# A change to a kernel

A Trainium2 kernel in raw Bass. Each change is traced through the code before it is run; then its result is given, and at the end why.

## The inputs

From the reference program:

~~~python
kernel_name = 'mk_seq_preln_d1_jaxref_r8_34bab7'
~~~

The reference program's inputs, by name, type and shape:

~~~text
L0_attn_x: float32 [2, 2048, 128]
L0_attn_in_W: float32 [128, 128]
L0_attn_in_b: float32 [128]
L0_attn_log_dt: float32 [128]
L0_attn_C: float32 [128, 32, 2]
L0_attn_log_A_real: float32 [128, 32]
L0_attn_A_imag: float32 [128, 32]
L0_attn_D_skip: float32 [128]
L0_attn_glu_W: float32 [256, 128]
L0_attn_glu_b: float32 [256]
L0_attn_out_W: float32 [128, 128]
L0_attn_out_b: float32 [128]
L0_ffn_router_w: float32 [128, 14]
L0_ffn_rms_w: float32 [14, 128]
L0_ffn_w1: float32 [14, 128, 256]
L0_ffn_w2: float32 [14, 256, 128]
L0_ffn_rms_w_s: float32 [2, 128]
L0_ffn_w1_s: float32 [2, 128, 256]
L0_ffn_w2_s: float32 [2, 256, 128]
~~~

## The kernel

This version passes the check below. Parts that the changes do not touch are left out, as marked.

~~~python
from contextlib import ExitStack
import numpy as np
import concourse.bass as bass
from concourse import mybir
F32 = mybir.dt.float32
U32 = mybir.dt.uint32
ALU = mybir.AluOpType
ACT = mybir.ActivationFunctionType
AX = mybir.AxisListType
P = 128
LN_EPS = 1e-5
RMS_EPS = 1.1920929e-07
# ... lines 13 to 19 left out
def build_kernel(nc, x, in_w, in_b, log_dt, c_par, log_a, a_imag, d_skip, glu_w, glu_b,
                 out_w, out_b, router_w, rms_w, w1, w2, rms_ws, w1s, w2s, out):
    B, L, D = x.shape
    N = a_imag.shape[1]
    NT = B * L // P
    NC = L // P
    NPAIR = D // 2
    NG, HG = 4, D // 4
    PG = HG // 2
# ... lines 29 to 41 left out
    ROW = D + 2
    NOWHERE = 1 << 20
    CH = NT // 4
# ... lines 45 to 48 left out
    HALF = NC // 2
    assert SH_FIRST + SH_LOOP * LOOPS == NT
    assert (NBLK - STEP) % UNROLL == 0 and (B, L, D, N) == (2, 2048, 128, 32) and (E, ES, HID) == (14, 2, 256)
    ctx = ExitStack()
    with ctx:
        def sb(name, shape, dt=F32):
            return ctx.enter_context(nc.sbuf_tensor(name, shape, dt))
        def sem(name):
            return ctx.enter_context(nc.semaphore(name))
        bank = [ctx.enter_context(nc.psum_tensor(f"bank{i}", [P, 512], F32)) for i in range(8)]
        x_sb = sb("x_sb", [P, NT, D])
        xn = sb("xn", [P, NT, D])
        xnT = sb("xnT", [P, 2, 512])
        u = sb("u", [P, D, NT])
        v1 = sb("v1", [P, D, 2, N])
# ... lines 64 to 71 stand in the diff
        rnd = area[:, 12288:13312]
# ... lines 73 to 81 stand in the diff
        y_sb = xn
        w1_sb = v1_flat[:, 4096:8192].rearrange("p (e m) -> p e m", e=EA)
        w2_sb = v1_flat[:, 0:4096].rearrange("p (e c d) -> p e c d", e=EA, c=HC)
        h0T = v2_flat[:, 0:4096]
        yT = v2_flat[:, 4096:5120].rearrange("p (z m) -> p z m", z=2)
        aT = v2_flat[:, 5120:6144].rearrange("p (z m) -> p z m", z=2)
        sg = v2_flat[:, 6144:7168].rearrange("p (z m) -> p z m", z=2)
        ga = v2_flat[:, 7168:8192].rearrange("p (z m) -> p z m", z=2)
        hx = area[:, 0:NT * 2 * ROW].rearrange("p (i k c) -> p i k c", i=NT, k=2)
# ... lines 91 to 97 left out
        which = u_flat[:, 960:960 + 8 * TILES].bitcast(U32).rearrange("p (i n) -> p i n", i=TILES)
        esum, bsum = [u_flat[0:1, 1024 + 128 * i:1024 + 128 * i + LOADS] for i in range(2)]
        xs = area[:, NT * 2 * ROW:NT * 2 * ROW + UNROLL * ROW].rearrange("p (z c) -> p z c", z=UNROLL)
        xsT = area[:, 9880:10264].rearrange("p (z c) -> p z c", z=3)
        act_sb = area[:, 10264:11032].rearrange("p (z c) -> p z c", z=3)
        yb = area[:, 11032:11032 + STEP * D].rearrange("p (z c) -> p z c", z=STEP)
        ysh = area[:, 11800:12824].rearrange("p (z e m) -> p z e m", z=2, e=ES * HC)
        wc = v2_flat[:, 5120:8192].rearrange("p (z w c) -> p z w c", z=STEP, w=2)
        yl = area[:, 0:8192].rearrange("p (i m) -> p i m", i=NT)
        ident = sb("ident", [P, P])
# ... lines 108 to 118 stand in the diff
        z33 = sb("z33", [P, N + 1])
        r33 = sb("r33", [P, N + 1])
# ... lines 121 to 134 left out
        den = sb("den", [P, N])
        t = [sb(f"t{i}", [P, N]) for i in range(8)]
# ... lines 137 to 147 stand in the diff
        roots = sb("roots", [P, CH, 2, 4])
        shift = sb("shift", [P, CH, 4])
        glubh = sb("glubh", [P, 1])
        rs0 = sb("rs0", [P, NT])
        rs1 = sb("rs1", [P, NT])
        rstd = sb("rstd", [P, NT])
        nmr = sb("nmr", [P, NT])
        rs2 = sb("rs2", [P, NT])
        rs1p = sb("rs1p", [P, NT])
# ... lines 157 to 171 left out
        pos = sb("pos", [P, 2, NT], U32)
        etab = sb("etab", [P, NBLK + STEP], U32)
        btab = sb("btab", [P, LOADS], U32)
        ptab = sb("ptab", [P, E], U32)
# ... lines 176 to 182 stand in the diff
        b_in = sem("b_in")
        const_ready = sem("const_ready")
        pool_step = sem("pool_step")
        dve_step = sem("dve_step")
# ... lines 187 to 189 left out
        abb_in = [sem(f"abb_in{g}") for g in range(NG)]
        abb_used = sem("abb_used")
        turns_ready = sem("turns_ready")
        psin_ready = sem("psin_ready")
# ... lines 194 to 202 stand in the diff
        xnT_ready = sem("xnT_ready")
        u_ps = sem("u_ps")
        u_ready = sem("u_ready")
        r0_ready = sem("r0_ready")
        mag_ready = sem("mag_ready")
# ... lines 208 to 217 stand in the diff
        lw_act = sem("lw_act")
        cbig_ready = sem("cbig_ready")
        cbig_zero = sem("cbig_zero")
        k_ps = sem("k_ps")
        k_ready = sem("k_ready")
        kp_out = [sem(f"kp_out{g}") for g in range(NG)]
# ... lines 224 to 232 stand in the diff
        y_ps = sem("y_ps")
        yq_ready = sem("yq_ready")
# ... lines 235 to 241 left out
        rms_ready = sem("rms_ready")
# ... lines 243 to 285 left out
        def table_product(engine, g, r):
            return engine.tensor_tensor(v1[:, g * HG:(g + 1) * HG, r], mag[:, g].rearrange("p (h n) -> p h n", h=HG),
                                        trig[g][:, r].rearrange("p (h n) -> p h n", h=HG), ALU.mult)
        def weigh_states(engine, link, b, lo, hi):
            c = slice(NC * b + lo, NC * b + hi)
            shape = [P, 2, NX, hi - lo]
            engine.tensor_tensor(mul1[:, :, :, c], lw[:, 1:3, :].unsqueeze(3).broadcast_to(shape), st[:, :, :, c], ALU.mult)
            link(engine.tensor_tensor(mul2[:, :, :, c], lw[:, 5, :].unsqueeze(1).unsqueeze(3).broadcast_to(shape),
                                      st[:, ::-1, :, c], ALU.mult))
            return engine.tensor_tensor(mul1[:, :, :, c], mul1[:, :, :, c], mul2[:, :, :, c], ALU.add)
        def state_copy(k, r, b, lo, hi):
            m, e = k // 2, k % 2
            return (s_bd[64 * e + 32 * r:64 * e + 32 * r + 32, m::2, e, NC * b + lo + 1:NC * b + hi + 1],
                    mul1[32 * k:32 * k + 32, r, :, NC * b + lo:NC * b + hi])
# ... lines 300 to 303 left out
        def _(sp):
# ... lines 305 to 308 left out
            def load_x(g):
                sp.dma_start(x_sb[:, 8 * g:8 * g + 8, :], x_tok[:, 8 * g:8 * g + 8, :]).then_inc(x_in[g], 16)
# ... lines 311 to 313 left out
            sp.dma_start(ab_dram.ap(), ab[:].rearrange("p a n -> p (a n)")).then_inc(ab_out, 16)
            sp.wait_ge(ab_out, 16)
# ... lines 316 to 337 stand in the diff
            sp.dma_start(w1_sb[:, 0:E], w1.rearrange("e p m -> p e m")).then_inc(ew_in, 16)
            sp.dma_start(w1_sb[:, E:EA], w1s.rearrange("e p m -> p e m")).then_inc(ew_in, 16)
# ... lines 340 to 345 left out
            for e in range(E):
                r = sp.value_load(ptab[0:1, e:e + 1], min_val=0, max_val=(NULL - 1) * P)
                sp.dma_start(xs_dram.ap()[bass.ds(r, P), :], xinit[:]).then_inc(pads_out, 16)
            sp.wait_ge(pads_out, 16 * (E + 1))
            xs_rows = xs_dram.ap().rearrange("(b p) c -> p b c", p=P)
            def load_rows(n, z0, routed=None):
                _, places = nc.values_load_multi_w_load_instructions(
                    btab[0:1, bass.ds(n, 4)], engines=[mybir.EngineType.SP], min_val=0, max_val=NULL)
                if routed is not None:
                    sp.wait_ge(rows_out, routed)
                for z, r in enumerate(places, z0):
                    sp.dma_start(xs[:, z, :], xs_rows[:, bass.ds(r, 1), :]
                                 .rearrange("p b c -> p (b c)")).then_inc(xs_in[z], 16)
            for z in range(0, UNROLL, 4):
                load_rows(z, z, 16 * 2 * NT if z == 0 else None)
# ... lines 361 to 370 left out
            for c in range(CH):
                rows = slice(4 * c, 4 * c + 4)
                sp.wait_ge(sum_ready, c + 1)
                sp.dma_start(out_tok[:, rows], x_sb[:, rows]).then_inc(out_done, 16)
# ... lines 375 to 378 left out
        def _(pool):
            g_ = nc.gpsimd
            steps = [0]
            def link(ins):
                steps[0] += 1
                ins.then_inc(pool_step, 1)
                pool.wait_ge(pool_step, steps[0])
            link(g_.memset(ident[:], 0.0))
            link(g_.affine_select(out=ident[:], in_=ident[:], compare_op=ALU.not_equal, fill=1.0,
                                  base=0, pattern=[[-1, P]], channel_multiplier=1))
            link(g_.memset(exch[:], 0.0))
            link(g_.affine_select(out=exch[:], in_=exch[:], compare_op=ALU.not_equal, fill=1.0,
                                  base=-(P - 1), pattern=[[1, P]], channel_multiplier=1))
# ... lines 392 to 406 stand in the diff
            link(ts(em[:], ey[:], 1.0 / FACT[9], None, ALU.mult))
            for k in (8, 7, 6, 5, 4, 3, 2, 1):
# ... lines 409 to 424 left out
            tt(er[:], er[:], tS[:], ALU.subtract)
# ... lines 426 to 429 left out
            link(tt(gr[:], gr[:], tmp[:], ALU.subtract))
# ... lines 431 to 440 left out
            link(tt(cb[:], cb[:], tmp[:], ALU.subtract))
            ts(q2[:, 0, :], er[:], 2.0, None, ALU.mult)
            link(ts(q2[:, 1, :], cb[:], -2.0, None, ALU.mult))
            tt(er[:], q2[:, 0, :], lr[:], ALU.mult)
            tt(tS[:], q2[:, 1, :], li[:], ALU.mult)
            tt(cb[:], q2[:, 0, :], li[:], ALU.mult)
            link(tt(tmp[:], q2[:, 1, :], lr[:], ALU.mult))
            tt(q1[:, 2, :], er[:], tS[:], ALU.add)
            tt(q1[:, 3, :], cb[:], tmp[:], ALU.subtract)
# ... lines 450 to 457 stand in the diff
            g_.iota(iota_e[:], pattern=[[1, E]], base=0, channel_multiplier=0, allow_small_or_imprecise_dtypes=True)
            g_.iota(region[:], pattern=[[RB * P, E]], base=0, channel_multiplier=0,
# ... lines 460 to 469 stand in the diff
                g_.tensor_tensor(x_sb[:, rows], x_sb[:, rows], outb_bc[:].unsqueeze(1).broadcast_to([P, 8, D]),
                                 ALU.add).then_inc(r0_ready, 1)
            pool.wait_ge(yq_ps, 8)
            ids = hx[:, :, :, D:D + 1].bitcast(U32).rearrange("p i k o -> p i (k o)")
            g_.iota(ids, pattern=[[2, NT], [1, 2]], base=0, channel_multiplier=2 * NT).then_inc(ids_ready, 1)
            pool.wait_ge(t0_ps, NG)
            g_.iota(seen[:, :, 0], pattern=[[RB, E]], base=0, channel_multiplier=0, allow_small_or_imprecise_dtypes=True)
            link(g_.memset(first, 1.0))
            g_.memset(first[:, :, 0:1], 0.0).then_inc(iota_ready, 1)
            pool.wait_ge(ids_ready, 1)
            for c in range(CH):
                pool.wait_ge(hx_ready, c + 1)
                pool.wait_ge(pos_ready, c + 1)
                for i in range(TILES * c, TILES * c + TILES):
                    for k in range(2):
                        pool.indirect_dma_start(out=xs_dram.ap(), out_offset=bass.IndirectOffsetOnAxis(ap=pos[:, k, i:i + 1], axis=0),
# ... lines 486 to 488 left out
            def send_block(z):
                pool.indirect_dma_start(out=y_dram.ap(), out_offset=bass.IndirectOffsetOnAxis(ap=ybi[:, z:z + 1].bitcast(U32), axis=0),
# ... lines 491 to 495 left out
            with pool.Fori(0, LOOPS) as it:
                for z in range(UNROLL):
                    pool.wait_ge(yb_ready, it * UNROLL + (STEP + z + 1 + 2))
                    g_.sem_inc(pool_turn, 1)
                    send_block(z % STEP)
        @block.vector
        def _(dve):
            v = nc.vector
            steps = [0]
            def link(ins):
# ... lines 506 to 511 stand in the diff
            link(v.tensor_scalar(q33[:], z33[:], -(MAGIC + 127.0), None, ALU.add))
            link(v.scalar_tensor_tensor(out=r33[:], in0=q33[:], scalar=-LN2_HI, in1=p33[:], op0=ALU.mult, op1=ALU.add))
# ... lines 514 to 522 left out
            v.engine_nop().then_inc(ab_ready, 1)
# ... lines 524 to 527 left out
            link(v.tensor_tensor(fr[:], fr[:], frq[:], ALU.subtract))
# ... lines 529 to 533 left out
            def ln_stats(g):
                dve.wait_ge(x_in[g], 16)
# ... lines 536 to 547 stand in the diff
                link(v.scalar_tensor_tensor(out=y0, in0=y1, scalar=1.68191391, in1=y0, op0=ALU.add, op1=ALU.mult))
                link(v.tensor_tensor(y1, ve[:], y0, ALU.mult))
                link(v.tensor_tensor(y1, y1, y0, ALU.mult))
                link(v.tensor_scalar(y2, y1, 0.375, -1.25, ALU.mult, ALU.add))
                link(v.tensor_tensor(y2, y2, y1, ALU.mult))
                link(v.scalar_tensor_tensor(out=rstd[:], in0=y2, scalar=1.875, in1=y0, op0=ALU.add, op1=ALU.mult))
# ... lines 554 to 564 stand in the diff
                    dve.wait_ge(mag_ready, g - 1)
                f = abb[g][:, :, N:2 * N]
                rv = rnd.rearrange("p (h n) -> p h n", h=HG)
                arg = trig[g][:, 1].rearrange("p (h n) -> p h n", h=HG)
                link(v.tensor_scalar(rv, f, srow[:, 0:1], MAGIC, ALU.mult, ALU.add))
                link(v.tensor_scalar(rnd, rnd, -MAGIC, None, ALU.add))
                ins = v.scalar_tensor_tensor(out=arg, in0=f, scalar=srow[:, 0:1], in1=rv,
                                             op0=ALU.mult, op1=ALU.subtract)
                link(ins)
                v.tensor_scalar(trig[g][:, 0].bitcast(U32), trig[g][:, 1].bitcast(U32), 0x7FFFFFFF, None,
                                ALU.bitwise_and).then_inc(arg_ready, 1)
# ... lines 576 to 648 stand in the diff
            li_b = lw[:, 3:5, :].unsqueeze(3).broadcast_to([P, 2, NX, B])
            for j in range(1, NC - 1):
# ... lines 651 to 656 left out
                if j == HALF - 1:
                    for b in range(B):
                        weigh_states(v, link, b, 0, HALF).then_inc(mul_ready, 1)
# ... lines 660 to 666 stand in the diff
                        dst, src = state_copy(k, r, b, HALF, NC - 1)
                        last = v.tensor_copy(dst, src)
# ... lines 669 to 679 left out
            def over_experts(a):
                return a.unsqueeze(2).broadcast_to([P, TILES, E])
            after, nb, cnb, wgt = [x_[:] for x_ in e14]
# ... lines 683 to 686 left out
            def need(step):
                dve.wait_ge(dve_step, step)
            def chunk_step(c, r):
                norm, routes = c < CH, 0 <= r < CH
                if norm:
                    k = slice(TILES * c, TILES * c + TILES)
                    src, y0, tmp, root = vars2[:, c], root0[:, c], roott[:, c], roots[:, c]
# ... lines 694 to 710 left out
                if norm:
# ... lines 712 to 715 left out
                    v.engine_nop().then_inc(x2_ready, 1)
                if routes:
# ... lines 718 to 720 left out
                    v.tensor_tensor(lgm, lg, over_experts(best[:, :, 0]), ALU.subtract).then_inc(lg_ready, 1)
# ... lines 722 to 794 left out
                if routes:
                    need(a)
                    v.tensor_tensor(hx[:, kr, 1, D + 1], hx[:, kr, 0, D + 1], e2[:], ALU.mult).then_inc(pos_ready, 1)
# ... lines 798 to 807 left out
            def add_shared(u_, from_bank):
                dve.wait_ge(so_ps, u_ + 1)
                row = x_sb[:, bass.ds(u_, 1), :].rearrange("p i d -> p (i d)")
                v.tensor_tensor(row, bank[from_bank][:, 0:D], row, ALU.add).then_inc(so_added, 1)
# ... lines 812 to 830 left out
            v.engine_nop().then_inc(btab_ready, 1)
            dve.wait_ge(o_ps, CH)
            v.engine_nop().then_inc(yb_ready, 2)
            def fetch_weights(at, z):
                r = dve.value_load(etab[0:1, bass.ds(at, 1)], min_val=0, max_val=(E - 1) * HID)
                v.tensor_copy(wc[:, z % STEP], v1_flat.rearrange("p (w m) -> p w m", w=2)[:, :, bass.ds(r, HID)]).then_inc(wc_ready, 1)
# ... lines 837 to 842 left out
            def finish_block(n, z):
# ... lines 844 to 846 left out
                v.tensor_copy(ybi[:, z:z + 1].bitcast(U32), xs[:, row, D:D + 1].bitcast(U32))
                v.tensor_scalar(yb[:, z], bank[4 + z % 2][:, 0:D], xs[:, row, D + 1:D + 2], None,
# ... lines 849 to 858 left out
            for c in range(CH):
                rows = slice(4 * c, 4 * c + 4)
                dve.wait_ge(y_in[c], 16)
                link(v.tensor_tensor(x_sb[:, rows], x_sb[:, rows], yl[:, rows, 0:D], ALU.add))
                v.tensor_tensor(x_sb[:, rows], x_sb[:, rows], yl[:, rows, D:2 * D], ALU.add).then_inc(sum_ready, 1)
        @block.scalar
        def _(act):
            a = nc.scalar
            steps = [0]
            def link(ins):
                steps[0] += 1
                ins.then_inc(act_step, 1)
                act.wait_ge(act_step, steps[0])
            act.dma_start(wnat[:, 0, :], in_w).then_inc(w_in, 16)
            act.dma_start(wnat[:, 1:3, :], glu_w.rearrange("(c p) h -> p c h", p=P)).then_inc(w_in, 16)
            act.dma_start(wnat[:, 3, :], out_w).then_inc(w_in, 16)
            act.dma_start(inb_bc[:], in_b.partition_broadcast(P)).then_inc(b_in, 16)
            act.dma_start(outb_bc[:], out_b.partition_broadcast(P)).then_inc(b_in, 16)
            act.dma_start(glub[:], glu_b.rearrange("(c p) -> p c", p=P), allow_slow_non_contiguous=True).then_inc(b_in, 16)
# ... lines 878 to 884 stand in the diff
                    act.wait_ge(u_ps, i - 1)
                a.copy(xnT[:, i % 2, :], bank[i % 2][:]).then_inc(xnT_ready, 1)
            act.wait_ge(const_ready, 1)
            act.wait_ge(ab_ready, 1)
            a.activation(mag128[:], ab[:, 0, :], ACT.Exp, scale=float(P))
            act.wait_ge(wT_ps, 1)
            a.copy(wT[:, 0:3].rearrange("p c m -> p (c m)"), bank[4][:, 0:3 * P])
            a.activation(wT[:, 3], bank[4][:, 3 * P:4 * P], ACT.Copy, scale=0.5).then_inc(wT_ready, 1)
            a.copy(rmsT[:], bank[5][:, 0:EA]).then_inc(rms_ready, 1)
            def magnitude(g):
                act.wait_ge(abb_in[g], 16)
                a.activation(mag[:, g].rearrange("p (h n) -> p h n", h=HG), abb[g][:, :, 0:N], ACT.Exp,
                             scale=srow[:, 0:1]).then_inc(mag_ready, 1)
            def sines(g):
                act.wait_ge(arg_ready, g + 1)
# ... lines 900 to 975 stand in the diff
                    for r in range(2):
                        dst, src = state_copy(k, r, b, HALF, NC - 1)
                        last = a.copy(dst, src)
            last.then_inc(sbd_act, 1)
            act.wait_ge(t0_ps, NG)
            def gelu(i):
                act.wait_ge(y_ps, i + 1)
                a.activation(yq[:, 512 * i:512 * i + 512], bank[i][:], ACT.Gelu).then_inc(yq_ready, 1)
            gelu(0)
            for i in range(0, 8, 2):
# ... lines 986 to 989 left out
                a.copy(y_tiles(i), bank[i][:].rearrange("p (x k c) -> p c x k", x=4, k=4)).then_inc(y_ready, 1)
            def copy_yT(c):
# ... lines 992 to 994 left out
                a.copy(yT[:, c % 2], bank[0][:]).then_inc(yT_ready, 1)
            def gate_glu(c):
# ... lines 997 to 999 left out
                a.activation(ga[:, c % 2], bank[2][:], ACT.Identity, bias=glub[:, 0:1]).then_inc(ga_ready, 1)
                a.activation(sg[:, c % 2], bank[3][:], ACT.Tanh, bias=glubh[:], scale=0.5).then_inc(sg_ready, 1)
            def normalise(c):
                act.wait_ge(scale_ready, c + 1)
                k = slice(4 * c, 4 * c + 4)
                for i in range(4):
                    last = a.activation(hx[:, 4 * c + i, 0, 0:D], x_sb[:, 4 * c + i, :], ACT.Identity,
                                        bias=shift[:, c, i:i + 1], scale=roots[:, c, 0, i:i + 1])
                last.then_inc(h0_ready, 1)
                act.wait_ge(h0_ready, c + 1)
                a.copy(hx[:, k, 1, 0:D], hx[:, k, 0, 0:D]).then_inc(hx_ready, 1)
            def copy_h0T(c):
                act.wait_ge(hT_ps, c + 1)
                a.copy(h0T[:, 512 * c:512 * c + 512], bank[5][:]).then_inc(hT_ready, 1)
# ... lines 1014 to 1048 left out
            def copy_xsT(n, z):
                act.wait_ge(xt_ps, n + 1)
                act.wait_ge(hid_ps, n + 1)
                a.copy(xsT[:, z % 3], bank[z % 2][:, 0:P]).then_inc(xt_ready, 1)
# ... lines 1053 to 1076 left out
                act.dma_start(yl[:, rows], y_tok[:, rows]).then_inc(y_in[c], 16)
        @block.tensor
        def _(pe):
# ... lines 1080 to 1122 stand in the diff
                    last.then_inc(v2_ps, 1)
# ... lines 1124 to 1175 stand in the diff
                last.then_inc(t0_ps, 1)
            pe.wait_ge(sbd_act, 1)
            pe.wait_ge(sbd_dve, 1)
            def read_states(i):
                for p in range(8 * i, 8 * i + 8):
                    m, x_ = p % 2, p // 2
                    last = mm(bank[i][64 * m:64 * m + 64, P * (x_ % 4):P * (x_ % 4) + P],
                              s_bd[:, p].rearrange("p e c -> p (e c)"), v2[:, p, :],
                              start=False, stop=(x_ % 4 == 3), skip_group_check=True)
                last.then_inc(y_ps, 1)
            def turn_gelu(i):
                pe.wait_ge(yq_ready, i + 1)
                for q in range(4):
                    last = tr(bank[i][:, P * q:P * q + P], yq[:, 512 * i + P * q:512 * i + P * q + P], ident[:])
# ... lines 1190 to 1197 left out
            def turn_y(c):
                if c:
                    pe.wait_ge(yT_ready, c)
                for q in range(4):
                    last = tr(bank[0][:, P * q:P * q + P], y_sb[:, 4 * c + q, :], ident[:])
                last.then_inc(yT_ps, 1)
            def glu_products(c):
# ... lines 1205 to 1209 left out
                mm(bank[3][:], wT[:, 2, :], yT[:, c % 2], start=True, stop=True).then_inc(ag_ps, 1)
# ... lines 1211 to 1232 left out
            def count_routes(c):
# ... lines 1234 to 1238 left out
                mm(here, ones[:], upto[:, :, 0:TILES].rearrange("p e i -> p i e"), start=False, stop=True).then_inc(rank_ps, 1)
# ... lines 1240 to 1256 left out
            mm(bank[1][:, 0:E], ones[:], upto[:, :, TILES], start=True, stop=True).then_inc(count_ps, 1)
# ... lines 1258 to 1282 left out
            def turn_rows(n, loads, z):
                pe.wait_ge(xs_in[z % UNROLL], loads)
                pe.wait_ge(xt_ready, n + 1)
                tr(bank[z % 2][:, 0:P], xs[:, z % UNROLL, 0:D], ident[:]).then_inc(xt_ps, 1)
# ... lines 1287 to 1337 left out
~~~

## The check

Each version is built for the chip and then run in the instruction-level simulator with its race detector on. The run must end, and the outputs must be finite and agree with the reference within bounds. A version can fail by a data race, a semaphore race, a deadlock, NaN or inf, wrong values, a read of memory that it has not written, or a refusal by the build. The simulator fills memory that was never written with NaN and refuses most reads of bytes that still belong to an earlier tile.

## Change 1, to the kernel above

~~~diff
--- before.py
+++ after.py
@@ -64,8 +64,9 @@
         v2 = sb("v2", [P, NPAIR, P])
         area = sb("area", [P, 13312])
         v2_flat = v2[:].rearrange("p q s -> p (q s)")
+        xn_flat = xn[:].rearrange("p i d -> p (i d)")
         abb = [a_.rearrange("p (h c) -> p h c", h=HG) for a_ in
-               (area[:, 0:2048], area[:, 2048:4096], v2_flat[:, 3584:5632], v2_flat[:, 5632:7680])]
+               (area[:, 0:2048], area[:, 2048:4096], xn_flat[:, 0:2048], xn_flat[:, 2048:4096])]
         mag = area[:, 4096:8192].rearrange("p (g m) -> p g m", g=NG)
         trig = [t_.rearrange("p (r m) -> p r m", r=2) for t_ in
                 (area[:, 8192:10240], area[:, 10240:12288], area[:, 0:2048], area[:, 2048:4096])]
@@ -73,9 +74,8 @@
         s_bd = area[:, 8192:12288].rearrange("p (q e c) -> p q e c", q=NPAIR, e=2)
         st = sb("st", [P, 2, NX, NT])
         v1_flat = v1[:].rearrange("p h r n -> p (h r n)")
-        xn_flat = xn[:].rearrange("p i d -> p (i d)")
         hank = [h_.rearrange("p (h t) -> p h t", h=HG)
-                for h_ in (area[:, 0:4096], area[:, 4096:8192], xn_flat, v1_flat[:, 4096:8192])]
+                for h_ in (xn_flat, area[:, 0:4096], area[:, 4096:8192], v1_flat[:, 4096:8192])]
         yq = area[:, 0:4096]
         mul1 = v1_flat[:, 0:2048].rearrange("p (r x t) -> p r x t", r=2, x=NX)
         mul2 = v1_flat[:, 2048:4096].rearrange("p (r x t) -> p r x t", r=2, x=NX)
@@ -108,11 +108,11 @@
         exch = sb("exch", [P, P])
         srow = sb("srow", [P, 1])
         halfpi = sb("halfpi", [P, 1])
-        mhalf = sb("mhalf", [P, NT])
+        zero = sb("zero", [P, 1])
         inb_bc = sb("inb_bc", [P, D])
         outb_bc = sb("outb_bc", [P, D])
         glub = sb("glub", [P, 2])
-        dskip = sb("dskip", [HG, NG])
+        dskip = sb("dskip", [P, NG])
         wnat = v2[:, NPAIR - 4:NPAIR, :]
         wT = sb("wT", [P, 4, P])
         p33 = sb("p33", [P, N + 1])
@@ -137,11 +137,13 @@
         q1 = sb("q1", [P, 4, N])
         q2 = sb("q2", [P, 2, N])
         lw = sb("lw", [P, 6, NX])
-        cbig = sb("cbig", [P, NG, 512])
-        ksb = sb("ksb", [HG, NG, 256])
+        cbig = sb("cbig", [P, NPAIR, 32])
+        ksb = sb("ksb", [P, NG, 256])
         stats = sb("stats", [P, NT, 6])
         mv = sb("mv", [P, NT, 2])
         ve = sb("ve", [P, NT])
+        wsum = sb("wsum", [P, 1])
+        rstdr = sb("rstdr", [P, NT])
         vars2 = sb("vars2", [P, CH, 2, 4])
         root0 = sb("root0", [P, CH, 2, 4])
         roott = sb("roott", [P, CH, 2, 4])
@@ -176,7 +178,7 @@
         xs_dram = nc.dram_tensor("xs_dram", [NROW, ROW], F32, kind="Internal")
         y_dram = nc.dram_tensor("y_dram", [ROUTES, D], F32, kind="Internal")
         ab_dram = nc.dram_tensor("ab_dram", [D, 2 * N], F32, kind="Internal")
-        kp_dram = nc.dram_tensor("kp_dram", [D, 256], F32, kind="Internal")
+        kp_dram = nc.dram_tensor("kp_dram", [NG * P, 256], F32, kind="Internal")
         par_in = sem("par_in")
         x_in = [sem(f"x_in{g}") for g in range(4)]
         w_in = sem("w_in")
@@ -194,9 +196,13 @@
         inv_ready = sem("inv_ready")
         btab_ready = sem("btab_ready")
         pads_out = sem("pads_out")
-        xn_ready = sem("xn_ready")
         scaled = sem("scaled")
-        xn_act = sem("xn_act")
+        rev_ps = sem("rev_ps")
+        centred = sem("centred")
+        dskip_zero = sem("dskip_zero")
+        dskip_in = sem("dskip_in")
+        st_act = sem("st_act")
+        st_dve = sem("st_dve")
         wT_ps = sem("wT_ps")
         wT_ready = sem("wT_ready")
         xnT_ps = sem("xnT_ps")
@@ -208,10 +214,8 @@
         arg_ready = sem("arg_ready")
         trig_ready = sem("trig_ready")
         v1_dve = sem("v1_dve")
-        v1_pool = sem("v1_pool")
         v2_ps = sem("v2_ps")
         v2_act = sem("v2_act")
-        v2_dve = sem("v2_dve")
         x0_ready = sem("x0_ready")
         q_ready = sem("q_ready")
         q_ps = sem("q_ps")
@@ -224,9 +228,6 @@
         hank_in = [sem(f"hank_in{g}") for g in range(NG)]
         t0_ps = sem("t0_ps")
         b_ps = sem("b_ps")
-        b_act = sem("b_act")
-        b_dve = sem("b_dve")
-        sbd_zero = sem("sbd_zero")
         mul_ready = sem("mul_ready")
         sbd_act = sem("sbd_act")
         sbd_dve = sem("sbd_dve")
@@ -316,22 +317,23 @@
             for g in range(NG):
                 src = bass.AP(ab_dram, g * HG * 2 * N, [[0, P], [1, HG * 2 * N]])
                 sp.dma_start(abb[g].rearrange("p h c -> p (h c)"), src).then_inc(abb_in[g], 16)
+            sp.wait_ge(dskip_zero, 1)
+            for b in range(4):
+                sp.dma_start(dskip[32 * b:32 * b + 8, :], d_skip.rearrange("(g b r) -> b r g", g=NG, b=4)[b],
+                             allow_slow_non_contiguous=True).then_inc(dskip_in, 16)
             for g in range(NG):
-                sp.wait_ge(k_ready, g + 1)
-                sp.dma_start(kp_dram.ap()[g * HG:(g + 1) * HG, :], ksb[:, g, :]).then_inc(kp_out[g], 16)
-                sp.wait_ge(kp_out[g], 16)
-                if g < 2:
+                if g == 0:
                     sp.wait_ge(mag_ready, NG)
                     sp.wait_ge(abb_used, NG)
-                    sp.wait_ge(v1_dve, NG)
-                    sp.wait_ge(v1_pool, NG)
-                if g == 2:
-                    sp.wait_ge(xnT_ps, 8)
-                if g == 3:
-                    sp.wait_ge(b_ps, 8)
+                elif g < 3:
+                    sp.wait_ge(v1_dve, 2 * NG)
+                else:
+                    sp.wait_ge(b_ps, NG)
                     sp.wait_ge(v2_ps, 16)
-                src = bass.AP(kp_dram, g * HG * 256, [[1, P], [256, HG], [1, P]])
-                sp.dma_start(hank[g], src).then_inc(hank_in[g], 16)
+                sp.wait_ge(kp_out[g], 16)
+                for b in range(4):
+                    src = bass.AP(kp_dram, (g * P + 32 * b) * 256, [[1, P], [256, 8], [1, P]])
+                    sp.dma_start(hank[g][:, 8 * b:8 * b + 8, :], src).then_inc(hank_in[g], 16)
             sp.wait_ge(xinit_ready, 1)
             sp.dma_start(xs_dram.ap()[NULL * P:NROW, :], xinit[:]).then_inc(pads_out, 16)
             sp.wait_ge(t0_ps, NG)
@@ -392,15 +394,12 @@
             link(g_.iota(srow[:], pattern=[[0, 1]], base=0, channel_multiplier=1,
                          allow_small_or_imprecise_dtypes=True))
             g_.memset(halfpi[:], PI / 2)
-            link(g_.memset(mhalf[:], -0.5))
+            link(g_.memset(zero[:], 0.0))
+            g_.memset(dskip[:], 0.0).then_inc(dskip_zero, 1)
             link(g_.memset(xinit[:], 0.0))
             g_.memset(xinit[:, D:D + 1].bitcast(U32), NOWHERE).then_inc(xinit_ready, 1)
             g_.memset(cbig[:], 0.0).then_inc(cbig_zero, 1)
             g_.memset(ksb[:], 0.0).then_inc(const_ready, 1)
-            def imaginary_half(g):
-                pool.wait_ge(mag_ready, g + 1)
-                pool.wait_ge(trig_ready, g + 1)
-                table_product(g_, g, 1).then_inc(v1_pool, 1)
             tt, ts = g_.tensor_tensor, g_.tensor_scalar
             pool.wait_ge(ab_ready, 1)
             link(ts(ey[:], ab[:, 0, :], -24.0, 1.0 / 32, ALU.max, ALU.mult))
@@ -450,8 +449,6 @@
             tt(q1[:, 0, :], mag128[:], cs128[:], ALU.mult)
             link(tt(q1[:, 1, :], mag128[:], sn[:, 1, :], ALU.mult))
             g_.engine_nop().then_inc(q_ready, 1)
-            for g in range(NG):
-                imaginary_half(g)
             link(g_.memset(ones[:], 1.0))
             link(g_.affine_select(out=upper[:], in_=ones[:], compare_op=ALU.is_gt, fill=0.0,
                                   base=0, pattern=[[1, P]], channel_multiplier=-1))
@@ -460,10 +457,8 @@
                     allow_small_or_imprecise_dtypes=True)
             g_.iota(blk[:], pattern=[[1, LOADS]], base=0, channel_multiplier=0,
                     allow_small_or_imprecise_dtypes=True).then_inc(iota_ready, 1)
-            pool.wait_ge(v1_dve, NG)
-            pool.wait_ge(v1_pool, NG)
-            g_.memset(area[:, 8192:12288], 0.0).then_inc(sbd_zero, 1)
-            pool.wait_ge(mul_ready, 2 * B)
+            pool.wait_ge(y_ps, 1)
+            pool.wait_ge(b_in, 48)
             pool.wait_ge(x0_ready, 1)
             for g in range(4):
                 rows = slice(8 * g, 8 * g + 8)
@@ -506,6 +501,10 @@
                 steps[0] += 1
                 ins.then_inc(dve_step, 1)
                 dve.wait_ge(dve_step, steps[0])
+            dve.wait_ge(w_in, 48)
+            link(v.tensor_reduce(out=wsum[:], in_=wnat[:, 0, :], axis=AX.X, op=ALU.add))
+            link(v.tensor_scalar(wsum[:], wsum[:], 1.0 / D, None, ALU.mult))
+            v.tensor_scalar(wnat[:, 0, :], wnat[:, 0, :], wsum[:, 0:1], None, ALU.subtract).then_inc(centred, 1)
             dve.wait_ge(par_in, 64)
             link(v.tensor_scalar(p33[:], p33[:], -87.0, 88.0, ALU.max, ALU.min))
             link(v.tensor_scalar(z33[:], p33[:], LOG2E, MAGIC + 127.0, ALU.mult, ALU.add))
@@ -536,12 +535,15 @@
                 for i in range(8 * g, 8 * g + 8):
                     last = v.bn_stats(stats[:, i, :], x_sb[:, i, :])
                 link(last)
-                for i in range(8 * g, 8 * g + 8):
-                    last = v.bn_aggr(mv[:, i, :], stats[:, i, :])
-                link(last)
             def ln_scale():
                 y0, y1, y2 = rs0[:], rs1[:], rs2[:]
-                link(v.tensor_scalar(ve[:], mv[:, :, 1], LN_EPS, None, ALU.add))
+                v.tensor_tensor(y0, stats[:, :, 1], stats[:, :, 4], ALU.add)
+                v.tensor_tensor(y1, stats[:, :, 1], stats[:, :, 4], ALU.subtract)
+                link(v.tensor_tensor(y2, stats[:, :, 2], stats[:, :, 5], ALU.add))
+                v.tensor_scalar(mv[:, :, 0], y0, 0.5, None, ALU.mult)
+                link(v.scalar_tensor_tensor(out=y1, in0=y1, scalar=0.25, in1=y1, op0=ALU.mult, op1=ALU.mult))
+                link(v.scalar_tensor_tensor(out=y1, in0=y2, scalar=1.0 / D, in1=y1, op0=ALU.mult, op1=ALU.add))
+                link(v.tensor_scalar(ve[:], y1, LN_EPS, None, ALU.add))
                 link(v.tensor_scalar(y0.bitcast(U32), ve[:].bitcast(U32), -0.5, RSQRT_SEED, ALU.mult, ALU.add))
                 link(v.scalar_tensor_tensor(out=y1, in0=ve[:], scalar=-0.703952253, in1=y0, op0=ALU.mult, op1=ALU.mult))
                 link(v.tensor_tensor(y1, y1, y0, ALU.mult))
@@ -554,11 +556,9 @@
                 v.tensor_scalar(rs1p[:], rstd[:], 1.0, None, ALU.add)
                 v.scalar_tensor_tensor(out=nmr[:], in0=mv[:, :, 0], scalar=-1.0, in1=rstd[:],
                                        op0=ALU.mult, op1=ALU.mult).then_inc(scaled, 1)
-            def ln_norm(g):
-                for i in range(8 * g, 8 * g + 8):
-                    last = v.tensor_scalar(xn[:, i, :], x_sb[:, i, :], mv[:, i, 0:1], rstd[:, i:i + 1],
-                                           ALU.subtract, ALU.mult)
-                last.then_inc(xn_ready, 1)
+            def reversed_roots():
+                dve.wait_ge(rev_ps, 1)
+                link(v.tensor_copy(rstdr[:], bank[0][:, 0:NT]))
             def table_args(g):
                 dve.wait_ge(abb_in[g], 16)
                 if g >= 2:
@@ -576,73 +576,46 @@
                 v.engine_nop().then_inc(abb_used, 1)
             def evict_u(i):
                 dve.wait_ge(u_ps, i + 1)
-                src = bank[2 + i % 2][:].rearrange("p (c h) -> p h c", c=4)
-                v.tensor_tensor(u[:, :, 4 * i:4 * i + 4], src, inb_bc[:].unsqueeze(2).broadcast_to([P, D, 4]),
-                                ALU.add).then_inc(u_ready, 1)
-            def real_half(g):
+                for c in range(4):
+                    last = v.scalar_tensor_tensor(out=u[:, :, 4 * i + c], in0=bank[2 + i % 6][:, P * c:P * c + P],
+                                                  scalar=rstdr[:, 4 * i + c:4 * i + c + 1], in1=inb_bc[:],
+                                                  op0=ALU.mult, op1=ALU.add)
+                last.then_inc(u_ready, 1)
+            def products(g):
                 dve.wait_ge(mag_ready, g + 1)
                 dve.wait_ge(trig_ready, g + 1)
                 table_product(v, g, 0).then_inc(v1_dve, 1)
-            def evict_k(g):
-                dve.wait_ge(k_ps, g + 1)
-                link(v.tensor_copy(ksb[:, g, 127:255], bank[7][HG * g:HG * g + HG, 0:P]))
-                v.tensor_tensor(ksb[:, g, 127:128], ksb[:, g, 127:128], dskip[:, g:g + 1], ALU.add).then_inc(k_ready, 1)
-            dve.wait_ge(const_ready, 1)
-            def evict_v2_odd(g):
-                for i in range(4 * g + 1, 4 * g + 4, 2):
-                    dve.wait_ge(v2_ps, i + 1)
-                    v.tensor_copy(v2[:, 4 * i:4 * i + 4, :], bank[4 + i % 3][:]
-                                  .rearrange("p (q s) -> p q s", q=4)).then_inc(v2_dve, 1)
+                table_product(v, g, 1).then_inc(v1_dve, 1)
             for g in range(4):
                 ln_stats(g)
             ln_scale()
             table_args(0)
-            ln_norm(0)
+            reversed_roots()
             table_args(1)
-            ln_norm(1)
-            table_args(2)
-            table_args(3)
-            real_half(0)
-            dve.wait_ge(b_in, 64)
-            evict_u(0)
-            evict_u(1)
-            real_half(1)
-            evict_u(2)
-            evict_u(3)
-            real_half(2)
+            dve.wait_ge(b_in, 48)
+            for i in range(8):
+                evict_u(i)
+            products(0)
             dve.wait_ge(q_ps, 1)
             dve.wait_ge(cbig_zero, 1)
             for e in range(2):
-                dst = cbig[64 * e:64 * e + 64].rearrange("p g m -> p (g m)")
-                for g in range(NG):
-                    lo = 512 * g + e
-                    last = v.tensor_copy(dst[:, lo:lo + 34 * 15 + 1:34], bank[7][0:64, HG * g + e:HG * (g + 1):2])
+                dst = cbig[64 * e:64 * e + 64].rearrange("p (b i) m -> p b (i m)", i=4)
+                last = v.tensor_copy(dst[:, :, e:e + 34 * 3 + 1:34],
+                                     bank[7][0:64, e:P:2].rearrange("p (b i) -> p b i", i=4))
             last.then_inc(cbig_ready, 1)
-            evict_u(4)
-            evict_u(5)
-            real_half(3)
-            evict_u(6)
-            evict_u(7)
-            dve.wait_ge(abb_used, NG)
-            evict_v2_odd(0)
+            table_args(2)
+            products(1)
             dve.wait_ge(lw_act, 1)
             v.tensor_scalar(lw[:, 2, :], lw[:, 1, :], -1.0, None, ALU.mult)
             v.tensor_scalar(lw[:, 3, :], lw[:, 4, :], -1.0, None, ALU.mult)
             link(v.tensor_scalar(lw[:, 5, :], lw[:, 5, :], -1.0, None, ALU.mult))
-            evict_v2_odd(1)
-            evict_k(0)
-            evict_k(1)
-            for i in range(8):
-                dve.wait_ge(b_ps, i + 1)
-                for m in range(2):
-                    k = 2 * m + 1
-                    for r in range(2):
-                        src = bank[i][64 + 32 * r:96 + 32 * r].rearrange(
-                            "p (j m e c) -> p j m e c", j=4, m=2, e=2)[:, :, m, 1, :]
-                        last = v.tensor_copy(st[32 * k:32 * k + 32, r, 4 * i:4 * i + 4, :], src)
-                last.then_inc(b_dve, 1)
-            link(v.engine_nop())
-            dve.wait_ge(b_act, 8)
+            table_args(3)
+            products(2)
+            products(3)
+            dve.wait_ge(b_ps, NG)
+            link(v.tensor_copy(st[:, :, 24:32, :], bank[3][:].rearrange("p (r x c) -> p r x c", r=2, x=8)))
+            v.engine_nop().then_inc(st_dve, 1)
+            dve.wait_ge(st_act, NG - 1)
             sv = st[:].rearrange("p r x (b j) -> p r x b j", b=B)
             m1, m2 = [rnd[:, 128 * i:128 * i + 128].rearrange("p (r x b) -> p r x b", r=2, x=NX) for i in range(2)]
             lr_b = lw[:, 0, :].unsqueeze(1).unsqueeze(3).broadcast_to([P, 2, NX, B])
@@ -660,7 +633,6 @@
             for b in range(B):
                 link(weigh_states(v, link, b, HALF, NC - 1))
                 v.engine_nop().then_inc(mul_ready, 1)
-            dve.wait_ge(sbd_zero, 1)
             for b in range(B):
                 for k in (1, 3):
                     for r in range(2):
@@ -878,7 +850,6 @@
             act.dma_start(rmsn[0:E, :], rms_w).then_inc(rms_in, 16)
             act.dma_start(rmsn[E:EA, :], rms_ws).then_inc(rms_in, 16)
             act.dma_start(rw[:], router_w).then_inc(rms_in, 16)
-            act.dma_start(dskip[:], d_skip.rearrange("(g p) -> p g", p=HG), allow_slow_non_contiguous=True).then_inc(b_in, 16)
             def evict_xnT(i):
                 act.wait_ge(xnT_ps, i + 1)
                 if i >= 2:
@@ -900,76 +871,68 @@
                 a.activation(trig[g][:, 1], trig[g][:, 1], ACT.Sin, scale=TWO_PI)
                 a.activation(trig[g][:, 0], trig[g][:, 0], ACT.Sin, scale=-TWO_PI,
                              bias=halfpi[:]).then_inc(trig_ready, 1)
+            for i in range(2):
+                evict_xnT(i)
             act.wait_ge(turns_ready, 1)
             a.activation(sn[:], fr[:], ACT.Sin, scale=TWO_PI)
             a.activation(cs128[:], frq[:, 1, :], ACT.Sin, scale=-TWO_PI, bias=halfpi[:])
             a.activation(sh[:], fr[:, 0, :], ACT.Sin, scale=TWO_PI / 2).then_inc(psin_ready, 1)
+            for i in range(2, 8):
+                evict_xnT(i)
             for g in range(NG):
                 magnitude(g)
-            def evict_v2(g, step=1):
-                for i in range(4 * g, 4 * g + 4, step):
+            def evict_v2(g):
+                for i in range(4 * g, 4 * g + 4):
                     act.wait_ge(v2_ps, i + 1)
                     a.copy(v2[:, 4 * i:4 * i + 4, :], bank[4 + i % 3][:]
                            .rearrange("p (q s) -> p q s", q=4)).then_inc(v2_act, 1)
-            def normalise_x(g):
-                act.wait_ge(scaled, 1)
-                for i in range(8 * g, 8 * g + 8):
-                    last = a.activation(xn[:, i, :], x_sb[:, i, :], ACT.Identity, bias=nmr[:, i:i + 1],
-                                        scale=rstd[:, i:i + 1])
-                last.then_inc(xn_act, 1)
             def evict_k(g):
                 act.wait_ge(k_ps, g + 1)
-                link(a.copy(ksb[:, g, 127:255], bank[7][HG * g:HG * g + HG, 0:P]))
-                a.activation(ksb[:, g, 127:128], bank[7][HG * g:HG * g + HG, 0:1], ACT.Identity,
+                link(a.copy(ksb[:, g, 127:255], bank[7][:, 0:P]))
+                a.activation(ksb[:, g, 127:128], bank[7][:, 0:1], ACT.Identity,
                              bias=dskip[:, g:g + 1]).then_inc(k_ready, 1)
-            normalise_x(2)
+                act.wait_ge(k_ready, g + 1)
+                act.dma_start(kp_dram.ap()[g * P:(g + 1) * P, :], ksb[:, g, :]).then_inc(kp_out[g], 16)
+            def evict_states(g):
+                act.wait_ge(b_ps, g + 1)
+                a.copy(st[:, :, 8 * g:8 * g + 8, :],
+                       bank[g][:].rearrange("p (r x c) -> p r x c", r=2, x=8)).then_inc(st_act, 1)
             sines(0)
-            evict_xnT(0)
-            evict_xnT(1)
             sines(1)
-            normalise_x(3)
-            evict_xnT(2)
-            evict_xnT(3)
+            act.wait_ge(q_ps, 1)
+            turned = bank[6][:, 0:P].rearrange("p (y q x) -> p y q x", y=2, q=2)
+            a.copy(lw[:, 0:2, :], turned[:, :, 0])
+            a.copy(lw[:, 4:6, :], turned[:, :, 1]).then_inc(lw_act, 1)
+            evict_states(0)
+            evict_v2(0)
             sines(2)
-            evict_xnT(4)
-            evict_xnT(5)
-            act.wait_ge(q_ps, 1)
-            for k in range(4):
-                for q, to in enumerate((0, 4, 1, 5)):
-                    last = a.copy(lw[32 * k:32 * k + 32, to, :], bank[6][32 * q:32 * q + 32, k:P:4])
-            last.then_inc(lw_act, 1)
+            act.wait_ge(dskip_in, 64)
+            evict_k(0)
+            evict_states(1)
+            evict_v2(1)
             sines(3)
-            evict_xnT(6)
-            evict_xnT(7)
-            act.wait_ge(abb_used, NG)
-            evict_v2(0, 2)
-            evict_v2(1, 2)
-            for i in range(8):
-                act.wait_ge(b_ps, i + 1)
-                for m in range(2):
-                    k = 2 * m
-                    for r in range(2):
-                        src = bank[i][32 * r:32 + 32 * r].rearrange(
-                            "p (j m e c) -> p j m e c", j=4, m=2, e=2)[:, :, m, 0, :]
-                        last = a.copy(st[32 * k:32 * k + 32, r, 4 * i:4 * i + 4, :], src)
-                last.then_inc(b_act, 1)
+            evict_k(1)
+            evict_states(2)
             evict_v2(2)
-            act.wait_ge(b_in, 64)
             evict_k(2)
             evict_v2(3)
             evict_k(3)
-            act.wait_ge(xn_ready, 2)
-            act.wait_ge(xn_act, 2)
-            for i in range(NT):
-                last = a.activation(x_sb[:, i, :], x_sb[:, i, :], ACT.Identity, bias=nmr[:, i:i + 1], scale=rs1p[:, i:i + 1])
-            last.then_inc(x0_ready, 1)
-            act.wait_ge(sbd_zero, 1)
+            act.wait_ge(v1_dve, 4)
+            link(a.copy(area[:, 8192:12288], zero[:].broadcast_to([P, 4096])))
+            def add_norm(lo, hi):
+                for i in range(lo, hi):
+                    last = a.activation(x_sb[:, i, :], x_sb[:, i, :], ACT.Identity, bias=nmr[:, i:i + 1],
+                                        scale=rs1p[:, i:i + 1])
+                return last
+            act.wait_ge(scaled, 1)
+            add_norm(0, NT // 2)
             for b in range(B):
                 act.wait_ge(mul_ready, b + 1)
                 for k in range(4):
                     for r in range(2):
                         dst, src = state_copy(k, r, b, 0, HALF)
                         a.copy(dst, src)
+            add_norm(NT // 2, NT).then_inc(x0_ready, 1)
             for b in range(B):
                 act.wait_ge(mul_ready, B + b + 1)
                 for k in (0, 2):
@@ -1080,43 +1043,46 @@
             mm, tr = nc.tensor.matmul, nc.tensor.transpose
             pe.wait_ge(const_ready, 1)
             pe.wait_ge(w_in, 48)
+            pe.wait_ge(centred, 1)
             for c in range(4):
                 last = tr(bank[4][:, P * c:P * c + P], wnat[:, c, :], ident[:])
             pe.wait_ge(rms_in, 48)
             tr(bank[5][:, 0:EA], rmsn[:], ident[0:EA, 0:EA]).then_inc(wT_ps, 1)
-            def turn_xn(i):
+            def turn_x(i):
                 if i % 2 == 0:
-                    pe.wait_ge(*((xn_ready, i // 2 + 1) if i < 4 else (xn_act, i // 2 - 1)))
+                    pe.wait_ge(x_in[i // 2], 16)
                 if i >= 2:
                     pe.wait_ge(xnT_ready, i - 1)
                 for c in range(4):
-                    last = mm(bank[i % 2][:, P * c:P * c + P], xn[:, 4 * i + c, :], exch[:], start=True, stop=True)
+                    last = mm(bank[i % 2][:, P * c:P * c + P], x_sb[:, 4 * i + c, :], exch[:], start=True, stop=True)
                 last.then_inc(xnT_ps, 1)
             def project_in(i):
                 pe.wait_ge(xnT_ready, i + 1)
                 if i == 0:
                     pe.wait_ge(wT_ready, 1)
-                if i >= 2:
-                    pe.wait_ge(u_ready, i - 1)
+                    pe.wait_ge(rms_ready, 1)
+                if i >= 6:
+                    pe.wait_ge(u_ready, i - 5)
                 for c in range(4):
-                    last = mm(bank[2 + i % 2][:, P * c:P * c + P], xnT[:, i % 2, P * c:P * c + P], wT[:, 0, :],
+                    last = mm(bank[2 + i % 6][:, P * c:P * c + P], xnT[:, i % 2, P * c:P * c + P], wT[:, 0, :],
                               start=True, stop=True)
                 last.then_inc(u_ps, 1)
+            def states(g):
+                pe.wait_ge(v1_dve, 2 * g + 2)
+                pe.wait_ge(u_ready, 8)
+                for x_ in range(8):
+                    for r in range(2):
+                        for k in range(4):
+                            h = HG * g + 4 * x_ + k
+                            last = mm(bank[g][32 * k:32 * k + 32, 256 * r + 32 * x_:256 * r + 32 * x_ + 32],
+                                      v1[:, h, r, :], u[:, h, :], start=True, stop=True)
+                last.then_inc(b_ps, 1)
             def turn_tables(g):
-                pe.wait_ge(v1_dve, g + 1)
-                pe.wait_ge(v1_pool, g + 1)
                 for i in range(4 * g, 4 * g + 4):
-                    if i >= 11:
-                        pe.wait_ge(v2_act, i - 6)
-                    elif i >= 3:
-                        pe.wait_ge(*((v2_act, (i - 3) // 2 + 1) if i % 2 else (v2_dve, (i - 2) // 2)))
-                    else:
-                        pe.wait_ge(rms_ready, 1)
+                    if i >= 3:
+                        pe.wait_ge(v2_act, i - 2)
                     if i == 2:
                         pe.wait_ge(lw_act, 1)
-                    if i == 8:
-                        pe.wait_ge(b_act, 8)
-                        pe.wait_ge(b_dve, 8)
                     for q in range(4):
                         p = 4 * i + q
                         last = tr(bank[4 + i % 3][:, P * q:P * q + P], v1[:, 2 * p:2 * p + 2].rearrange("p h r n -> p (h r n)"), ident[:])
@@ -1124,52 +1090,42 @@
             def impulse(g):
                 if g == 0:
                     pe.wait_ge(cbig_ready, 1)
-                if g < 2:
-                    pe.wait_ge(v2_act, 2 * g + 2)
-                    pe.wait_ge(v2_dve, 2 * g + 2)
                 else:
-                    pe.wait_ge(v2_act, 4 * g)
-                for j in range(PG):
-                    last = mm(bank[7][HG * g:HG * g + HG, 0:P], cbig[:, g, 32 * j:32 * j + 32], v2[:, PG * g + j, :],
-                              start=(j == 0), stop=(j == PG - 1))
+                    pe.wait_ge(k_ready, g)
+                pe.wait_ge(v2_act, 4 * g + 4)
+                for i in range(4):
+                    for b in range(4):
+                        p = PG * g + 4 * b + i
+                        last = mm(bank[7][32 * b:32 * b + 32, 0:P], cbig[:, p, :], v2[:, p, :],
+                                  start=(i == 0), stop=(i == 3), skip_group_check=True)
                 last.then_inc(k_ps, 1)
-            turn_xn(0)
+            turn_x(0)
             for i in range(8):
                 if i < 7:
-                    turn_xn(i + 1)
+                    turn_x(i + 1)
+                if i == 6:
+                    pe.wait_ge(xnT_ready, 7)
+                    pe.wait_ge(scaled, 1)
+                    mm(bank[0][:, 0:NT], exch[:], rstd[:], start=True, stop=True).then_inc(rev_ps, 1)
                 project_in(i)
-                if i == 5:
-                    pe.wait_ge(q_ready, 1)
-                    tr(bank[6][:, 0:P], q1[:].rearrange("p q n -> p (q n)"), ident[:])
-                    tr(bank[7][0:64, 0:P], q2[:].rearrange("p q n -> p (q n)"), ident[:]).then_inc(q_ps, 1)
-            turn_tables(0)
-            impulse(0)
-            turn_tables(1)
-            impulse(1)
             pe.wait_ge(u_ready, 8)
-            pe.wait_ge(v1_dve, NG)
-            pe.wait_ge(v1_pool, NG)
-            pe.wait_ge(v2_act, 4)
-            pe.wait_ge(v2_dve, 4)
-            pe.wait_ge(k_ready, 2)
-            for i in range(8):
-                for q in range(8):
-                    p = 8 * i + q
-                    last = mm(bank[i][:, 64 * q:64 * q + 64], v1[:, 2 * p:2 * p + 2].rearrange("p h r n -> p (h r n)"),
-                              u[:, 2 * p:2 * p + 2, :].rearrange("p h c -> p (h c)"), start=True, stop=True)
-                last.then_inc(b_ps, 1)
-            turn_tables(2)
-            impulse(2)
-            turn_tables(3)
-            impulse(3)
+            pe.wait_ge(q_ready, 1)
+            for c in range(4):
+                for k in range(4):
+                    mm(bank[6][32 * k:32 * k + 32, 32 * c:32 * c + 32], q1[:, c, :], ident[:, k:P:4], start=True, stop=True)
+            tr(bank[7][0:64, 0:P], q2[:].rearrange("p q n -> p (q n)"), ident[:]).then_inc(q_ps, 1)
+            for g in range(NG):
+                states(g)
+                turn_tables(g)
+                impulse(g)
             pe.wait_ge(k_ready, NG)
+            pe.wait_ge(v2_act, 16)
+            pe.wait_ge(st_act, NG - 1)
+            pe.wait_ge(st_dve, 1)
             for g in range(NG):
-                pe.wait_ge(hank_in[g], 16)
+                pe.wait_ge(hank_in[g], 64)
                 for q in range(HG):
                     h = HG * g + q
-                    if h % 16 == 0:
-                        pe.wait_ge(b_act, h // 16 + 1)
-                        pe.wait_ge(b_dve, h // 16 + 1)
                     k, x_ = h % 4, h // 4
                     last = mm(bank[x_ // 4][32 * k:32 * k + 32, P * (x_ % 4):P * (x_ % 4) + P], u[:, h, :], hank[g][:, q, :],
                               start=(x_ % 4 == 0), stop=False, skip_group_check=True)
~~~

### Trace

1. Hunks in diff order.
- `abb[2]`, `abb[3]` move to `xn_flat`; `hank[0..2]` become `xn_flat`, `area[0:4096]`, `area[4096:8192]`.
- `zero` replaces `mhalf`; `dskip` and `ksb` grow to 128 partitions; `cbig` becomes [P,64,32]; `wsum` and `rstdr` are new; `kp_dram` has NG*P rows.
- Semaphores: `xn_ready`, `xn_act`, `v1_pool`, `v2_dve`, `b_act`, `b_dve`, `sbd_zero` go; `rev_ps`, `centred`, `dskip_zero`, `dskip_in`, `st_act`, `st_dve` come.
- SP: dskip loads, new waits before the hank loads, four loads per group.
- Pool: the imaginary tables and the `s_bd` memset leave; new waits before the `outb_bc` add.
- DVE: weight centring, statistics from `stats`, reversed roots, `evict_u` with scale, both products, the `sbd_zero` wait removed.
- ACT: new order, `evict_k` issues the DMA, `evict_states`, the zero fill of `area[:, 8192:12288]`, `add_norm`.
- PE: `turn_x` on raw x, banks 2..7 for u, 32-column states, new impulse.

2. Is the centring sound? DVE waits `w_in` 48, sums each row of `wnat[:, 0, :]`, links, scales, links, subtracts, and increments `centred`. PE waits `centred` before the transposes. Row-centred weights times raw x, scaled by rstd, equals the normalised product. `rstdr` is `exch` times `rstd`, reversed over partitions just as `x_sb` times `exch` reverses tokens. The values hold.

3. Do the statistics agree? With halves of 64, y2/D plus 0.25*(difference of means)^2 is the variance; `y0*0.5` is the mean. The linked instructions separate each read of y0, y1, y2 from its producer. `scaled` comes after `rstd`. This holds.

4. PE front. i=0: `turn_x(0)`, `turn_x(1)`, then `project_in(0)` into bank 2 after `wT_ready` and `rms_ready`, so banks 4 and 5 are free. i=5 uses bank 7. At i=6, `turn_x(7)` writes bank 1; `xnT_ready` 7 proves bank 0 was evicted before the `rev_ps` matmul; `project_in(6)` needs `u_ready` 1. DVE reaches `evict_u(0)` once `rev_ps` is 1. ACT's `evict_xnT(7)` needs `u_ps` 6, given by `project_in(5)`. No cycle.

5. q stage: after `u_ready` 8, bank[6] at row 32k+m, column 32c+x holds `q1[4x+k, c, m]`. c=2y+q, so q=0 fills lw 0,1 and q=1 fills lw 4,5, the old mapping (0,4,1,5 for c=0..3). Each start clears only its quadrant, and none of these accumulate. `turn_tables` reaches bank 6 at i=2 after `lw_act`.

6. States: h = 32g+4x+k; columns 256r+32x up to 32 wide, 512 in total; `evict_states` reads (r x c) into `st[:, :, 8g:8g+8]`. Last group is DVE's `24:32` from bank 3. Shapes match. Before banks 0..3 are rewritten, PE waits `st_act` 3 and `st_dve` 1.

7. Impulse: pair p=16g+4b+i uses `cbig[:, p, :]` with columns 2i+e; output rows 32b+2i+e, h=32g+8b+2i+e. The dskip rows 32b+r and the hank source rows g*128+32b+r agree. The four interleaved groups lie in four different quadrants of bank 7, which the Trainium skill's PSUM page calls independent. Bank 7 reuse waits `k_ready` g. All 128 rows are written, since each M is 32.

8. Could the middle deadlock? g=0: `v2_act` 4, `cbig_ready`; ACT does `evict_states(0)`, `evict_v2(0)`, then `sines(2)` needs `arg_ready` 3. DVE gives it in `table_args(2)` after cbig, whose `q_ps` is past. `sines(3)` needs `table_args(3)`, after `lw_act`, already incremented. `products(3)` gives `v1_dve` 8, so `states(3)` gives `b_ps` 4. SP waits `dskip_zero`, which Pool gives early; `dskip_in` reaches 64 for `evict_k(0)`. No cycle.

9. Overlays. `hank[0]` over abb[2], abb[3] waits `mag_ready` 4 and `abb_used` 4. `hank[1]`, `hank[2]` over trig[2], trig[3] and mag wait `v1_dve` 8. `hank[3]` over upper v1 waits `b_ps` 4 and `v2_ps` 16. mul1 and mul2 overlay h 0..63, last read by `turn_tables(1)`, issued before `states(3)`; matmuls complete in order, so `b_ps` 4 covers it.

10. Who zeroes `s_bd` now, and who waits for it? It is `area[:, 8192:12288]`, the old trig[0], trig[1]. ACT waits `v1_dve` 4, then runs `link(a.copy(area[:, 8192:12288], zero[:].broadcast_to([P, 4096])))`. That link orders only ACT's own queue. The earlier readers, products 0 and 1, are covered.

11. DVE also writes there: `for k in (1, 3)` ... `last = v.tensor_copy(dst, src)`, with dst from `state_copy`, at b=0, k=1, r=0 `s_bd[64:96, 0::2, 1, HALF+1:NC]`. The line before this loop, `dve.wait_ge(sbd_zero, 1)`, is gone with its semaphore. Which wait replaces it? DVE's last printed wait on ACT is `dve.wait_ge(st_act, NG - 1)`. The third `st_act` comes from `evict_states(2)`, and ACT then does `evict_v2(2)`, `evict_k(2)`, `evict_v2(3)`, `evict_k(3)` and only then the fill. So `st_act` 3 says nothing about the fill.

12. Can another path order them? `mul_ready` runs from DVE to ACT. ACT first waits on it after the fill, and DVE never waits for ACT's answer. `link` in DVE waits `dve_step` alone. `sbd_act` is waited by PE. The body of the scan loop is left out (lines 651-656) but unchanged; nothing printed suggests a wait on ACT there, and the new fill has no semaphore but `act_step`. DVE's copies and ACT's fill touch the same bytes with no order. If the fill came late, it would wipe states.

13. Other places: Pool's add waits `x0_ready`, incremented after both `add_norm` calls; `b_in` totals 48 with three DMAs. `add_norm` overwrites x only after `scaled`, and ACT's own `xnT_ps` 8 covers PE's reads. `zero` is linked before `const_ready`, which ACT waits.

14. The rest of the restructuring closes. The one open place is the write-write pair on `s_bd` between ACT's fill and DVE's `state_copy`, left by the removed wait. The long DVE scan probably lets the fill finish first in time, so values may look right, but a race detector that asks for order should report it. Forecast: data race. The remaining doubt is an unseen wait in the omitted scan lines.

Verdict before the run: it fails with a data race (chance of passing: 17 in 100).

### Result

The version failed with a data race.

~~~text
RaceCondition: Single-core race (core 0)
READ(srow) without proper synchronization with prior op WRITE(srow) which is Pool instruction #10, but this READ is only synchronized with Pool instructions through #4.
Prior Instruction I-739 :  PL Iota wait:S[pool_step]>=4 out=[dt.float32@srow_set:[[1, 128], [1, 1]]] pattern=[[0, 1]] base=0 channel_multiplier=1  update:S[pool_step]++1
Current Instruction I-1299 : DVE TensorScalarPtr wait:S[abb_in0]>=16 out=[dt.float32@area_set+12288:[[13312, 128], [1, 1024]]] in=[dt.float32@area_set+32:[[13312, 128], [64, 32], [1, 32]], dt.float32@srow_set:[[1, 128], [1, 1]], 12582912] op0=AluOpType.mult reverse0=False op1=AluOpType.add reverse1=False apply_transpose=False is_tensor_scalar_addr=False is_scalar_tensor_tensor=False is_tensor_tensor_scan=False negate_second_output=False  update:S[dve_step]++1
~~~

## Trying a fix

The DVE's first read of `srow`, in `table_args(0)`, follows `abb_in0` >= 16 but is ordered only after Pool instructions through #4. The writer is Pool's iota, #10; `pool_step` >= 4 belongs to that iota. The DVE's deleted `dve.wait_ge(const_ready, 1)` stood before `table_args(0)`, and Pool increments `const_ready` after the linked iota. The DMA wait proves `abb[0]` landed, not `srow`. A repair can restore that wait before `table_args(0)`; it then covers all four calls. Steps 10 to 12 found a second lost order: the ACT fill of `area[:, 8192:12288]` against the DVE's `s_bd` copies. The fill must signal `sbd_zero`, awaited by ACT and by the DVE before its copies. This keeps the fill on ACT.

~~~diff
--- before.py
+++ after.py
@@ -229,4 +229,5 @@
         t0_ps = sem("t0_ps")
         b_ps = sem("b_ps")
+        sbd_zero = sem("sbd_zero")
         mul_ready = sem("mul_ready")
         sbd_act = sem("sbd_act")
@@ -590,4 +591,5 @@
                 ln_stats(g)
             ln_scale()
+            dve.wait_ge(const_ready, 1)
             table_args(0)
             reversed_roots()
@@ -634,4 +636,5 @@
                 link(weigh_states(v, link, b, HALF, NC - 1))
                 v.engine_nop().then_inc(mul_ready, 1)
+            dve.wait_ge(sbd_zero, 1)
             for b in range(B):
                 for k in (1, 3):
@@ -919,5 +922,6 @@
             evict_k(3)
             act.wait_ge(v1_dve, 4)
-            link(a.copy(area[:, 8192:12288], zero[:].broadcast_to([P, 4096])))
+            a.copy(area[:, 8192:12288], zero[:].broadcast_to([P, 4096])).then_inc(sbd_zero, 1)
+            act.wait_ge(sbd_zero, 1)
             def add_norm(lo, hi):
                 for i in range(lo, hi):
~~~

Pool reaches `const_ready` before it waits for anything from the DVE, so the first wait adds no cycle. ACT's fill needs `v1_dve` 4, `v2_ps` 16 and `k_ps` 4, none of which depends on the DVE's late copies, so `sbd_zero` cannot deadlock. One increment serves two waits for 1, and the semaphore total stays below the old one plus one. The remaining risk is a further race that the first stop hid, likely around left-out lines. Chance of passing: 80 in 100.

The patched version passed the check.

The run confirms the repair of the `srow` read: the restored wait supplies the missing order, and the rest of the change stands. It gives up the overlap of `table_args(0)` with Pool's setup up to the `ksb` memset. The `sbd_zero` hunks mend the other place the code shows, but no run tested them alone, so they are not proven. The patched version was not run on a chip.

## Why change 1 failed

A DVE read of Pool-written bytes needs a wait, direct or through another engine, that reaches that Pool write. The rule rests on the message and the code. Before the change, the bare `const_ready` wait protected every `table_args` call. Among the printed waits only the first call is exposed: `reversed_roots()` waits `rev_ps`, and PE had itself waited `const_ready`, so `table_args(1)` and later calls are covered.

The Trainium skill's page "Trainium Architecture — The Big Picture" calls unsynchronised concurrent access to the same memory a real hazard, so a chip could read a stale `srow`. The iota is early and DVE waits for DMAs first, so a wrong read is timing dependent and perhaps rare (not run).

The trace in hindsight. The trace forecast the right outcome, a data race, by a cause that the message does not name. Steps 10 to 12 decided it. Step 14 is false: "The one open place is the write-write pair on `s_bd`"; the `srow` read in `table_args(0)` was open too and was reported first. Step 1 lists the `sbd_zero` semaphore as gone but not the deleted `dve.wait_ge(const_ready, 1)`, so no step tested that wait. The `s_bd` pair looks real from the printed lines, though no message reports it. Step 12 rested partly on the left-out scan lines, and the pass of the patched version, which orders the pair, does not settle that doubt.

To carry over. When a hunk deletes a helper next to a bare wait, list every buffer that wait ordered for the engine, here the Pool-written `srow`, and check each remaining access up to the next wait that reaches the same write, directly or through another engine.
